# A change to a kernel

A Trainium2 kernel in Tile. Each change is traced through the code before it is run; then its result is given, and at the end why.

## The inputs

From the reference program:

~~~python
kernel_name = 'mk_conv_preact_d2_conv_nchw256_f8a961'
def setup_inputs(seed: int = 0):
    np.random.seed(seed)
    _w = jnp.asarray
    def _rec_inputs():
        import jax
        import jax.numpy as jnp
        _gk = jax.random.key(seed)
        x = -0.0002928 + 1 * jax.random.normal(jax.random.fold_in(_gk, 1), (4, 256, 64, 64), jnp.float32)
        return x
    x = _rec_inputs()
    def _L0_conv_setup():
        import jax, jax.numpy as jnp
        import numpy as np
        from jax import lax
        NUM_HEADS = 8
        HEAD_DIM = 32
        DIM = NUM_HEADS * HEAD_DIM
        SR = 2
        B, H, W = (4, 64, 64)
        key = jax.random.key(seed)
        ks = jax.random.split(key, 6)
        x = jax.random.normal(ks[0], (B, DIM, H, W), dtype=jnp.float32)
        Wq = jax.random.normal(ks[1], (DIM, DIM), dtype=jnp.float32) * (1.0 / np.sqrt(DIM))
        Wk = jax.random.normal(ks[2], (DIM, DIM, SR, SR), dtype=jnp.float32) * (1.0 / np.sqrt(DIM * SR * SR))
        Wv = jax.random.normal(ks[3], (DIM, DIM, SR, SR), dtype=jnp.float32) * (1.0 / np.sqrt(DIM * SR * SR))
        rel_h = jax.random.normal(ks[4], (1, NUM_HEADS, HEAD_DIM, 1, H // SR), dtype=jnp.float32)
        rel_w = jax.random.normal(ks[5], (1, NUM_HEADS, HEAD_DIM, W // SR, 1), dtype=jnp.float32)
        return {'x': x, 'Wq': Wq, 'Wk': Wk, 'Wv': Wv, 'rel_h': rel_h, 'rel_w': rel_w}
    _L0_conv_all = _L0_conv_setup()
    _L0_conv_in = {k: v for k, v in _L0_conv_all.items() if k in ('Wq', 'Wk', 'Wv', 'rel_h', 'rel_w', )}
    del _L0_conv_all
    def _L1_conv_setup():
        import jax, jax.numpy as jnp
        import numpy as np
        from jax import lax
        DIM = 256
        NUM_HEADS = 8
        AREA = 4
        HEAD_DIM = DIM // NUM_HEADS
        def _conv1x1(x, w, b):
            return jnp.einsum('bchw,oc->bohw', x, w) + b[None, :, None, None]
        def _dwconv7(x, w, b):
            y = lax.conv_general_dilated(x, w, window_strides=(1, 1), padding=[(3, 3), (3, 3)], dimension_numbers=('NCHW', 'OIHW', 'NCHW'), feature_group_count=x.shape[1])
            return y + b[None, :, None, None]
        key = jax.random.key(seed)
        ks = jax.random.split(key, 7)
        B, C, H, W = (4, DIM, 64, 64)
        x = jax.random.normal(ks[0], (B, C, H, W), dtype=jnp.float32)
        s = 0.02
        w_qkv = jax.random.normal(ks[1], (3 * C, C), dtype=jnp.float32) * s
        b_qkv = jnp.zeros((3 * C,), dtype=jnp.float32)
        w_pe = jax.random.normal(ks[2], (C, 1, 7, 7), dtype=jnp.float32) * s
        b_pe = jnp.zeros((C,), dtype=jnp.float32)
        w_proj = jax.random.normal(ks[3], (C, C), dtype=jnp.float32) * s
        b_proj = jnp.zeros((C,), dtype=jnp.float32)
        return {'x': x, 'w_qkv': w_qkv, 'b_qkv': b_qkv, 'w_pe': w_pe, 'b_pe': b_pe, 'w_proj': w_proj, 'b_proj': b_proj}
    _L1_conv_all = _L1_conv_setup()
    _L1_conv_in = {k: v for k, v in _L1_conv_all.items() if k in ('w_qkv', 'b_qkv', 'w_pe', 'b_pe', 'w_proj', 'b_proj', )}
    del _L1_conv_all
    return {
        "x": x,
        "L0_conv_Wq": _L0_conv_in["Wq"],
        "L0_conv_Wk": _L0_conv_in["Wk"],
        "L0_conv_Wv": _L0_conv_in["Wv"],
        "L0_conv_rel_h": _L0_conv_in["rel_h"],
        "L0_conv_rel_w": _L0_conv_in["rel_w"],
        "L1_conv_w_qkv": _L1_conv_in["w_qkv"],
        "L1_conv_b_qkv": _L1_conv_in["b_qkv"],
        "L1_conv_w_pe": _L1_conv_in["w_pe"],
        "L1_conv_b_pe": _L1_conv_in["b_pe"],
        "L1_conv_w_proj": _L1_conv_in["w_proj"],
        "L1_conv_b_proj": _L1_conv_in["b_proj"],
    }
~~~

## The kernel

This version passes the check below. Parts that the changes do not touch are left out, as marked.

~~~python
from collections import deque
from contextlib import ExitStack
import concourse.bass as bass
import concourse.tile as tile
from concourse import mybir
from concourse.masks import make_identity
from concourse._compat import with_exitstack
FP = mybir.dt.float32
I32 = mybir.dt.int32
AF = mybir.ActivationFunctionType
ALU = mybir.AluOpType
AX = mybir.AxisListType
P = 128
B, C, HH, WW = 4, 256, 64, 64
N = HH * WW
# ... lines 16 to 19 left out
RA = HH // NAREA
MK = 1024
NKT = MK // P
CH = 512
NCH = N // CH
RC = CH // WW
HALO = 3
# ... lines 27 to 39 left out
BLOCKS = [("A", b) for b in range(B)] + [("B", b) for b in range(B)]
UNITS = 2 * NCH
PHASES = -(-2 * len(BLOCKS) * UNITS * NKT // 3)
# ... lines 43 to 60 left out
):
# ... lines 62 to 69 left out
    xmid = [[dram.tile([P, CT, CH], FP, name=f"xmid_{b}_{c}") for c in range(NCH)] for b in range(B)]
    vala = [[dram.tile([4, HD, NH, 4 * TX, XT], FP, name=f"vala_{b}_{a}") for a in range(NAREA)] for b in range(B)]
    vals = [dram.tile([HH + 2 * HALO, TX, C, XT], FP, name=f"vals_{b}") for b in range(B)]
    conv = [dram.tile([C, HD, NY, WW // TX], FP, name=f"conv_{b}") for b in range(B)]
# ... lines 74 to 84 left out
    for c in range(NCH):
# ... lines 86 to 141 left out
    def at(g, j, f):
        g, j = g + int(j // NKT), int(j % NKT)
        plan.setdefault((g, j), []).append(f)
    side, quick, quick_at = deque(), deque(), [-9]
    now, last = [-1], len(BLOCKS) * UNITS * NKT
    phase = [0]
    upcoming, held = [], []
    def task(parts, f, *args, due, ready=None):
        side.append([parts, f(*args), False, ready, due * NKT])
    def task_at(step, parts, f, *args, due, ready=None, lag=1):
        expected = [step * 2 // 3 + 1 + lag, parts]
        upcoming.append(expected)
        def give():
            upcoming.remove(expected)
            task(parts, f, *args, due=due, ready=ready)
        at(0, step, give)
# ... lines 158 to 187 left out
    def pressure():
        total, most = 0, 0.0
        for parts, _, started, ready, due in sorted(side, key=lambda t: t[4]):
            if started or ready is None or ready():
                total += parts
                most = max(most, total / max((due - now[0]) / 1.5 - 1, 1))
# ... lines 194 to 243 left out
    def stats_of(key):
        if key not in stats:
            stats[key] = pool.tile([P, CT, NCH, 6], FP, tag="st", name=f"st_{key[0]}{key[1]}", bufs=2)
# ... lines 247 to 251 left out
    def plan_norm(key, g, j):
# ... lines 253 to 287 left out
        if key == ("A", 0):
            at(g - 1, 0, lambda: keep_busy(44))
        at(g, j, aggregate)
        at(g, j + (2 if g >= 0 else 1), lambda: soon(lambda: quietly(means, 4)))
        at(g, j + (6 if g >= 0 else 3), lambda: soon(lambda: quietly(variances, 10)))
# ... lines 293 to 313 left out
            accs[g] = pool.tile([P, 4, CH], FP, tag="acc", name="acc", bufs=2)
        return accs[g]
    def pair_of(h):
        return slice(2 * (h % 2), 2 * (h % 2) + 2)
    def acc_half(g, u):
        return acc_of(g).rearrange("p (l b) (u n) -> p u b l n", l=2, u=2)[:, u]
    def parts_of(f):
        full, half = (3 * f + 1) // 2, (3 * f // 2 + 1, 0) if f % 2 == 0 else (3 * f // 2, 1)
        return (full if full < last else None), (half if half[0] < last else None)
    def score_product(out, s, h, cols):
        g, j = divmod(s, NKT)
        rows, unit = slice(HD * h, HD * h + HD), units[g]
        return [
            T.matmul(
                out[n : n + WIDE], lhsT=unit[2]()[rows, unit[0], j * P + n : j * P + n + WIDE],
                rhs=unit[1]()[rows, cols], start=True, stop=True,
            )
            for n in range(0, P, WIDE)
        ]
    def scores(f):
        full, half = parts_of(f)
        a, b, c = [ps_banks(n, "s") for n in ((0, 1, 2) if f % 2 == 0 else (0, 2, 1))]
        every = slice(0, CH)
        def half_product(h):
            u = half[1]
            return score_product(
                c[:, h // 2, HC * (h % 2) : HC * (h % 2) + HC], half[0], h, slice(HC * u, HC * u + HC)
            )
        if half is not None:
            for h in (1, 3):
                for first in half_product(h):
                    first.then_inc(in_bank, 1)
                    tc.add_to_no_dep_group(f"first_{f}", first.ins)
                    tc.no_tile_sem_insts.add(first.ins.name)
                    bank_count[0] += 1
        for h in (0, 2, 1, 3):
            score_product((a, b)[h % 2][:, h // 2, :], full, h, every)
        if half is not None:
            second = [product for h in (0, 2) for product in half_product(h)]
            second[0].wait_op(in_bank, bank_count[0], "sem-ge")
            tc.declare_fence(second[0].ins, group=f"first_{f}")
        def exp_full(n):
            g, j = divmod(full, NKT)
            if j == 0:
                p = acc_of(g)[:, pair_of(n), :]
            else:
                p = pool.tile([P, 2, CH], FP, tag="p", name="p", bufs=PB)
            made_p[full, n] = p
            S.activation(p, (a, b)[n], AF.Exp, scale=SCALE)
        def exp_half():
            if half is None:
                return
            (g, j), u = divmod(half[0], NKT), half[1]
            if j == 0:
                p = acc_half(g, u)
            else:
                p = pool.tile([P, 2, CH], FP, tag="p", name="p", bufs=PB).rearrange("p b (l n) -> p b l n", l=2)
            made_p[half[0], 2 + u] = p
            S.activation(p, c.rearrange("p b (l n) -> p b l n", l=2), AF.Exp, scale=SCALE)
        return [lambda: exp_full(0), lambda: exp_full(1), exp_half]
    def weighted(s, av, u=None):
        g, j = divmod(s, NKT)
        unit, v = units[g], units[g][3]()
        for h in range(4):
            if u is None:
                out, rhs = av[HD * h : HD * h + HD, :], made_p[s, h % 2][:, h // 2, :]
            else:
                out = av[HD * h : HD * h + HD, HC * u : HC * u + HC]
                rhs = made_p[s, 2 + u][:, h // 2, h % 2, :]
            T.matmul(
                out, lhsT=v[:, j, unit[0] * P + HD * h : unit[0] * P + HD * h + HD], rhs=rhs,
                start=(j == 0 and not u), stop=(j == NKT - 1), skip_group_check=True,
            )
    def add_up(s, n):
        g = s // NKT
        p, acc = made_p[s, n], acc_of(g)
        to = acc[:, pair_of(n), :] if n < 2 else acc_half(g, n - 2)
        V.tensor_add(to, to, p)
    def divisors(g, *extra):
        dens[g] = ps_side("den") if g < len(units) - 1 else ps_banks(2, "den")[:, 0, :]
# ... lines 394 to 400 stand in the diff
                    dens[g][HD * h : HD * h + HD, :], lhsT=ones, rhs=p(h),
                    start=(n == 0), stop=(n == len(sets) - 1),
                )
    def divide(g, unit):
        den_sb = pool.tile([P, CH], FP, tag="cout", name="den_sb", bufs=2)
        few = pool.tile([P, 2, CH // HD], FP, tag="few", name="few", bufs=2)
        S.copy(den_sb, dens.pop(g))
        G.dma_start(few[:, 0, :], den_sb[0:P:HD, :].rearrange("h (q n) -> h q n", n=CH // HD))
        made = {}
        def reciprocals():
            rb = made["rb"] = pool.tile([P, CH], FP, tag="rb", name="rb", bufs=1)
            recs = dram.tile([4, CH], FP, tag="recs", name=f"recs_{g}", bufs=4)
            V.reciprocal(few[:, 1, :], few[:, 0, :])
            V.tensor_reduce(sums[:, :, g], few, AX.X, ALU.add)
            G.dma_start(recs.rearrange("h (q n) -> (h q) n", n=CH // HD), few[:, 1, :])
            for h in range(4):
                G.dma_start(rb[HD * h : HD * h + HD, :], recs[h : h + 1, :].to_broadcast([HD, CH]))
        def multiply():
            V.tensor_mul(unit[4]()[:, unit[0], :], avs.pop(g), made["rb"])
        end = len(units) - 1 - g
        at(*((g + 2, 0) if end > 2 else (g + 1, 6 if end == 2 else 5)), reciprocals)
# ... lines 422 to 428 stand in the diff
        return atts[key]
    def plan_a(b, u, prep):
        key = ("A", b)
        early = prep - (5 if b == 1 else 8 if b else 0)
        areas = {}
        seen = {}
        def look(c):
            seen[c] = first[c] if b == 0 else load_chunk(b, c, "xs")
        def add_stats(c, t):
            V.bn_stats(out=stats_of(key)[:, t, c, :], in_=seen[c][:, t, :])
        taps, fetched = {}, {}
        def load(a):
            fetched["a", a] = phase[0] if now[0] >= 0 else -4
            areas[a] = [first[2 * a + half] if b == 0 else load_chunk(b, 2 * a + half, "xa") for half in range(2)]
        def make_taps(a, n):
            t, i, half = n // 4, n // 2 % 2, n % 2
            if n == 0:
                h = pool.tile([P, CT, TA], FP, tag="h", name=f"taps_{b}_{a}", bufs=3)
                taps[a] = h.rearrange("p t (u w n) -> p t u w n", u=2, w=2)
            normalize(
                key,
                taps[a][:, t, i, :, P * half : P * half + P].rearrange("p w (i j) -> p w i j", j=32),
                areas[a][half].rearrange("p t (i u j w) -> p t u w i j", u=2, w=2, j=32)[:, t, i], t,
                b == 0 and a == 0 and half == 1,
            )
            if n == 7:
                areas.pop(a)
        def make_k(a, qd):
            if "k" not in taps:
                taps["k"] = k_tile(key)
            settle(("taps", b, a))
            k, ps = taps["k"], ps_side(f"k0ps_{b}_{a}_{qd}")[:, :256]
            for n in range(8):
                t, i, w = n // 4, n // 2 % 2, n % 2
                product(
                    ps, lhsT=wk0_sb[:, t, 2 * i + w, qd * P : (qd + 1) * P], rhs=taps[a][:, t, i, w],
                    start=(n == 0), stop=(n == 7),
                )
                if n % 2 and n < 7:
                    yield
            S.copy(k[:, qd, a * 256 : (a + 1) * 256], ps)
            rows = k[:, qd, a * 256 : (a + 1) * 256].rearrange("p (i j) -> p i j", j=32)
            V.tensor_add(rows, rows, relh_sb[:, qd : qd + 1, :].to_broadcast([P, 8, 32]))
            V.tensor_add(rows, rows, relw_sb[:, qd, 8 * a : 8 * a + 8].unsqueeze(2).to_broadcast([P, 8, 32]))
            if a == NAREA - 1:
                ks["A", b, qd] = k
        def make_v(a, m):
            if "v" not in taps:
                taps["v"] = v_tile(key)
            settle(("taps", b, a))
            v, ps = taps["v"], ps_side(f"v0ps_{b}_{a}_{m}")[:, :C]
            for n in range(8):
                t, i, w = n // 4, n // 2 % 2, n % 2
                product(
                    ps, lhsT=taps[a][:, t, i, w, m * P : (m + 1) * P], rhs=wv0_sb[:, t, 2 * i + w, :],
                    start=(n == 0), stop=(n == 7),
                )
                if n % 2 and n < 7:
                    yield
            S.copy(v[:, 2 * a + m, :], ps)
            if a == NAREA - 1 and m == 1:
                vs[key] = v
        for c in range(NCH):
            at(early + c // 2, 4 * (c % 2), lambda c=c: look(c))
            for t in range(CT):
                lag = (5 + 2 * t if b == 1 else 8 + 2 * t if b else 3)
                at(early + c // 2, 4 * (c % 2) + lag, lambda c=c, t=t: add_stats(c, t))
        plan_norm(key, early + (5 if b > 1 else 4), 3 if b > 1 else 4 if b else 1)
        for a in range(NAREA):
            g = prep + (1 + 3.6 * a if b == 1 else 0.05 + 3.7 * a if b else 6 + 2.2 * a)
            at(0, int(NKT * (g - 2.4)), lambda a=a: load(a))
            for n in range(8):
                at(0, (max(int(NKT * (g - 1.9)), 3) if b else int(NKT * (g - 1.6))) + n, lambda a=a, n=n: later(("taps", b, a), lambda: make_taps(a, n), after(key, fetched["a", a] + 4)))
            for n in range(2):
                if b == 0 and a and n:
                    held.append((4, make_k, a, n))
                else:
                    task_at(int(NKT * (g + 0.6 * n)), 4, make_k, a, n, due=min(g + 3.7, u) if a < 3 or not n else u + 0.3, ready=normed("taps", b, a))
                task_at(
                    int(NKT * (g + 0.6 * n + 1.2)), 4, make_v, a, n, due=min(g + 4.2, u - 0.2), ready=normed("taps", b, a)
# ... lines 509 to 534 left out
        def store_chunk(c):
            xc = xcs.pop(c)
            for t in range(CT):
                V.bn_stats(out=stats_of(("B", b))[:, t, c, :], in_=xc[:, t, :])
            nc.sync.dma_start(xmid[b][c], xc)
        for c in range(NCH):
            g = u + 2 * c
            at(g - 3, 4, lambda c=c: fetch(c))
            for t in range(CT):
                at(g - 2, 1 + 2 * t, lambda c=c, t=t: later(
                    ("hq", b, c), lambda: norm_chunk(c, t), after(key, fetched["q", c] + 5), True
                ))
            for qd in range(2):
                task_at(NKT * (g - 2) + 4, 2, make_q, c, qd, due=g - 0.3, ready=normed("hq", b, c))
            at(g + 3, 0, lambda c=c: load_residual(c))
            at(g + 4, 1, lambda c=c: add_residual(c))
            at(g + 4, 2, lambda c=c: store_chunk(c))
# ... lines 552 to 561 left out
    def plan_b(b, u):
        key = ("B", b)
# ... lines 564 to 572 left out
        def make_k(a, qd, half):
            settle(("hs", b, a))
            if qd == 0 and half == 0:
                kvs["k"] = k_tile(("B", b, a))
# ... lines 577 to 588 left out
            if qd == 1 and half == 1:
                ks["B", b, a] = k
# ... lines 591 to 593 left out
        def make_v(a, n):
            if n == 0:
                kvs["v"] = v_tile(("B", b, a))
# ... lines 597 to 601 left out
            if n == 3:
                vs["B", b, a] = v
        def make_q(c, qd):
# ... lines 605 to 617 left out
            if qd == 1:
                qs["B", b, c] = q
        for a in range(NAREA):
            g = u + 4 * a
            at(g - 6, 3, lambda a=a: load(a))
            for t in range(CT):
                at(g - 5, 2 + 3 * t, lambda a=a, t=t: later(("hs", b, a), lambda: norm(a, t), after(key, since[a] + 6), True))
            for n in range(4):
                task_at(
                    NKT * (g - 4) + 1 + 4 * n, 2, make_k, a, n // 2, n % 2, due=g - 0.4, ready=normed("hs", b, a)
                )
            for n in range(4):
                at(g - 4, 3 + 2 * n, lambda a=a, n=n: load_v(a, n))
                at(g - 2, 1 + 2 * n, lambda a=a, n=n: make_v(a, n))
        for c in range(NCH):
            for qd in range(2):
                task_at(
                    NKT * (u + 2 * c - 2) + 1, 2, make_q, c, qd, due=u + 2 * c - 0.5, ready=normed("hs", b, c // 2)
# ... lines 636 to 641 left out
            need(convolved, b)
            if t == 0:
                rest[c] = chunk_tile(f"cv_{b}_{c}")
            cv = rest[c]
            for y in range(c * RC, (c + 1) * RC):
                n, r = y // TY, TY - 1 - y % TY
                nc.sync.dma_start(
                    cv[:, t, :].rearrange("p (f r x) -> p r f x", f=TX, r=RC)[:, y - c * RC],
                    conv[b][t * P : (t + 1) * P, r * TX : (r + 1) * TX, n, :],
                )
        def by_column(a):
            return a.rearrange("p (f q) -> p q f", f=TX)
        def add_conv(c):
            cv, att = rest[c], atts["B", b, c]
            for t in range(CT):
                V.scalar_tensor_tensor(
                    by_column(cv[:, t, :]), by_column(cv[:, t, :]), bpe_sb[:, t : t + 1],
                    att[:, t, :].rearrange("p (q f) -> p q f", f=TX), ALU.add, ALU.add,
                )
        def project(c, to):
            cv, ps = rest[c], ps_side(f"ops_{b}_{c}_{to}")
            for t in range(CT):
                product(
                    ps, lhsT=wp_sb[:, t, to * P : (to + 1) * P], rhs=cv[:, t, :], start=(t == 0), stop=(t == CT - 1)
                )
                if t == 0:
                    yield
            xm = made_x[c]
            x_to = xm[:, to, :].rearrange("p (q f) -> p q f", f=TX)
            V.scalar_tensor_tensor(x_to, by_column(ps), bproj_sb[:, to : to + 1], x_to, ALU.add, ALU.add)
            if to == 1:
                rest.pop(c)
                nc.sync.dma_start(ov[b][:, :, c * CH : (c + 1) * CH], made_x.pop(c))
        whole = {}
        def shift_last(c):
            x = whole[c] = chunk_tile(f"x_{b}_{c}")[:, 0, :]
            S.activation(
                x.rearrange("p (q f) -> p q f", f=TX), by_column(rest[c][:, 1, :]), AF.Identity, bias=bpe_sb[:, 1:2]
            )
        def add_last(c):
            att = atts["B", b, c][:, 0, :].rearrange("p (q f) -> p q f", f=TX)
            V.scalar_tensor_tensor(att, by_column(rest[c][:, 0, :]), bpe_sb[:, 0:1], att, ALU.add, ALU.add)
        def project_last(c):
            xm, att, unit = made_x[c], att_of(("B", b, c)), len(units) - 1
            den, av = dens.pop(unit), avs.pop(unit)
            ps = [ps_banks(n, f"ops{n}")[:, 0, :] for n in range(CT)]
            rb = pool.tile([P, CH], FP, tag="p", name="rb", bufs=PB)
            halves, every = [slice(0, HC), slice(HC, CH)], slice(0, CH)
            terms = [(1, whole[c], every), (1, att[:, 1, :HC], halves[0])]
            terms += [(0, att[:, 0, :], every), (1, att[:, 1, HC:], halves[1])]
            for n, (t, rhs, cols) in enumerate(terms):
                if n % 2:
                    V.reciprocal(rb[:, cols], den[:, cols])
                    V.tensor_mul(rhs, av[:, cols], rb[:, cols])
                elif n:
                    to_multiply.pop()()
                    add_last(c)
                for to in range(CT):
                    for i in range(4):
                        rows = slice(HD * i, HD * i + HD)
                        T.matmul(
                            ps[to][rows, cols], lhsT=wp_sb[:, t, to * P + HD * i : to * P + HD * i + HD], rhs=rhs,
                            start=(n == 0), stop=(n > 1), skip_group_check=True,
                        )
            unused = pool.tile([P, 2, CH], FP, tag="p", name="unused", bufs=PB)
            for n, row in enumerate((den, rb)):
                S.activation(unused[:, n, :], row, AF.Copy, accum_out=sums[:, n, unit:])
            for cols in halves:
                for to in range(CT):
                    V.scalar_tensor_tensor(
                        xm[:, to, cols], ps[to][:, cols], bproj_sb[:, to : to + 1], xm[:, to, cols], ALU.add, ALU.add
                    )
                    nc.sync.dma_start(
                        ov[b][:, to, c * CH + cols.start : c * CH + cols.stop], xm[:, to, cols]
                    )
            within = pool.tile([P, 2 * len(units)], FP, tag="p", name="within", bufs=PB)
            V.tensor_scalar(within, sums.rearrange("p k g -> p (k g)"), LIMIT, None, ALU.is_le)
            least = pool.tile([P, 1], FP, tag="least", name="least", bufs=1)
            V.tensor_reduce(least, within, AX.X, ALU.min)
            count = ps_side("count")[0:1, 0:1]
# ... lines 722 to 728 stand in the diff
                at(g - 2, 4, lambda c=c: load_residual(c))
                at(g - 2, 7, lambda c=c: shift_last(c))
                at(g - 1, 3, lambda c=c: project_last(c))
                continue
            for t in range(CT):
                at(g - 2, 5 + 3 * t, lambda c=c, t=t: load_rest(c, t))
            at(g - 1, 6, lambda c=c: load_residual(c))
            at(g, j, lambda c=c: add_conv(c))
            for to in range(CT):
# ... lines 738 to 744 stand in the diff
                n % 2,
                lambda n=n: need(qs, ("B", b, n // 2))[:, n % 2, :],
                lambda n=n: need(ks, ("B", b, n // 4)),
                lambda n=n: need(vs, ("B", b, n // 4)),
                lambda n=n: att_of(("B", b, n // 2)),
            )
            for n in range(UNITS)
        ]
    def plan_zeros(g):
        def zeros():
            width = vals[0][0].rearrange("f c x -> (f c x)").shape[0] // P
            zero = pool.tile([P, max(3 * width, BY * BX * C // P)], FP, tag="rows", name="zero", bufs=2)
            V.memset(zero, 0.0)
            flat = bands.rearrange("k y x c -> (k y x c)").rearrange("(p n) -> p n", p=P)
            nc.sync.dma_start(flat, zero[:, : flat.shape[1]])
            for b in range(B):
                for lo, hi in ((0, HALO), (HALO + HH, HH + 2 * HALO)):
                    nc.sync.dma_start(
                        vals[b][lo:hi].rearrange("r f c x -> (r f c x)").rearrange("(p n) -> p n", p=P),
                        zero[:, : (hi - lo) * width],
                    )
        def taps():
            tap = pool.tile([NTAP, C], FP, tag="cout", name="tap", bufs=2)
            nc.sync.dma_start(tap, wpe.rearrange("c k -> k c"))
            for n in range(7):
                nc.sync.dma_start(
                    bands[:, TY - 1 : TY + 6, TX + 5 - n, :].rearrange("k y c -> y k c"),
                    tap[n : n + 43 : 7, :].rearrange("y (k c) -> y k c", c=TC),
                )
        made = {}
        def matrices(k, dcs):
            if k not in made:
                made[k] = pool.tile([NP, 2, TY, TX * TC], FP, tag="band", name=f"made_{k}", bufs=2)
            band = made[k]
            for dc in dcs:
                p = NP // 2 * (dc // 2 % 2) + dc % 2
                nc.sync.dma_start(
                    band[p : p + 2 * (TY + 6) - 1 : 2, dc // 4],
                    bass.AP(
                        tensor=bands.tensor, offset=bands.offset + (k * BY * BX + TX + 5 - dc) * TC,
                        ap=[[BX * TC, TY + 6], [BX * TC, TY], [1, TX * TC]],
                    ),
                )
        def keep(k):
            nc.sync.dma_start(mats[k], made.pop(k))
        at(g, 0, zeros)
        at(g, 4, taps)
        for k in range(C // TC):
            for n in range(TX + 6):
                at(g + 1, 6 * k + n, lambda k=k, n=n: matrices(k, [n]))
            at(g + 1, 6 * k + 11, lambda k=k: keep(k))
    stored, convolved, written = {}, {}, [-9, -9]
    def plan_values(b, c, start):
        made = {}
        def load():
            made["at"] = phase[0]
            made["h"] = chunk_tile(f"hv_{b}_{c}")
            nc.sync.dma_start(made["h"], xmid[b][c])
        def norm(t):
            normalize(("B", b), made["h"][:, t, :], made["h"][:, t, :], t)
        def values(t):
            vout = pool.tile([P, RC, TX, XT], FP, tag="vout", name=f"vout_{b}_{c}_{t}", bufs=2)
            written.append(phase[0])
            V.memset(vout[:, :, :, 0], 0.0)
            V.memset(vout[:, :, :, 1 + WW // TX :], 0.0)
            settle(("hv", b, c))
            h = made["h"]
            ps = ps_side(f"vals_ps_{b}_{c}_{t}")
            for tt in range(CT):
                product(
                    ps, lhsT=wqkv_sb[:, tt, 2, t * P : (t + 1) * P], rhs=h[:, tt, :],
                    start=(tt == 0), stop=(tt == CT - 1),
                )
                if tt == 0:
                    yield
            S.activation(
                vout[:, :, :, 1 : 1 + WW // TX], ps.rearrange("p (r x f) -> p r f x", r=RC, f=TX), AF.Identity,
                bias=bqkv_sb[:, 2, t : t + 1],
            )
            for n in range(2):
# ... lines 825 to 838 left out
        at(0, when - 5, load)
        for t in range(CT):
            at(0, when + 5 + t, lambda t=t: later(("hv", b, c), lambda: norm(t), after(("B", b), made["at"] + 6), True))
        for t in range(CT):
            task_at(
                when + 7, 2, values, t, due=start + 4,
                ready=lambda: written[-2] + 4 <= phase[0] and normed("hv", b, c)(), lag=1 + 4 * t,
            )
    loaded, begun_conv = {}, set()
    shares = deque((b, k) for b in range(B) for k in range(C // TC))
    def load_share():
# ... lines 850 to 854 left out
        for c in range(NCH):
# ... lines 856 to 880 left out
        ps = ps_side(f"conv_ps_{b}_{n}")
        for k in range(2):
            band, xs, _ = loaded.pop((b, 2 * n + k))
            for i in range(2):
                for half in range(2):
                    for m in range(4):
                        T.matmul(
                            ps[HD * m : HD * m + HD, (2 * k + i) * size : (2 * k + i + 1) * size].rearrange(
                                "p (y x) -> p y x", y=NY
                            ),
                            lhsT=band[:, half].rearrange("p y (x c) -> p (y x) c", c=TC)[:, :, 4 * i + m],
                            rhs=xs[:, half, :, 4 * i + m, : WW // TX], start=(half == 0), stop=(half == 1),
                        )
            if k == 0:
                load_share()
                yield
        out = pool.tile([P, 4, size], FP, tag="cout", name=f"cout_{b}_{n}", bufs=2)
        S.copy(out.rearrange("p i y -> p (i y)"), ps)
        nc.sync.dma_start(
            conv[b][16 * n : 16 * n + 16].rearrange("(i c) m y x -> (c m) i (y x)", i=4), out
        )
        load_share()
        if n == C // 16 - 1:
            convolved[b] = True
        yield
    def plan_conv(b, n, start):
        when = int(start * NKT)
        if n == 0:
            at(0, when - 8, lambda: begun_conv.add(b))
        def chained():
            return all(k in loaded and loaded[k][2] + 6 <= phase[0] for k in ((b, 2 * n), (b, 2 * n + 1)))
        task_at(when, 2, convolve, b, n, due=start + 2.5, ready=chained, lag=5)
    units = []
    for i, (layer, b) in enumerate(BLOCKS):
        u = i * UNITS
        if layer == "A":
            units += plan_a(b, u, u - UNITS)
            plan_norm(("B", b), u + UNITS + 2, 3)
        else:
            units += plan_b(b, u)
    plan_zeros(2)
    for b in range(B):
        for c in range(NCH):
            plan_values(b, c, (18.4, 43.8, 52.2, 68.3)[b] + (1.7, 0.95, 1.4, 3.1)[b] * c)
        for n in range(C // 16):
            plan_conv(b, n, (33, 52, 71, 94)[b] + (1.17, 1.17, 1.2, 1.17)[b] * n)
    def do(g, j):
        for f in plan.pop((g, j), []):
            f()
    for g, j in sorted(k for k in plan if k[0] < 0):
        do(g, j)
        while side:
            advance()
    engines = mybir.EngineType
    ctx.enter_context(
        tc.manual_schedule(engines={engines.PE, engines.Activation, engines.DVE, engines.Pool, engines.SP})
    )
    final = len(units) - 1
    av_of, weights_left, sums_left, opened = {}, {}, {}, set()
    to_add, to_divide = deque(), deque()
    def accumulate(s, u):
        g = s // NKT
        if g not in weights_left:
            av_of[g] = psum.tile([P, CH], FP, tag=banks[0], name="av", bufs=1)
            weights_left[g] = 2 * NKT
        weighted(s, av_of[g], u)
        weights_left[g] -= 2 if u is None else 1
        if weights_left[g] <= 2 * (NKT - 1):
            opened.add(g)
    def evict(g, count=False):
        if weights_left[g] == 0 and g in av_of:
            if count:
                copies[0] += 1
                return
            avs[g] = pool.tile([P, CH], FP, tag="av", name="av_sb", bufs=2)
            S.copy(avs[g], av_of.pop(g))
    def add_ready():
        for _ in range(len(to_add)):
            s, n = to_add.popleft()
            g = s // NKT
# ... lines 961 to 967 stand in the diff
                to_divide.append(g)
    def side_parts(budget):
        if not side or not choose():
            return 0
        mine, done = side[0], 0
        while done < budget and side and side[0] is mine:
            advance()
            done += 1
        return done
    def boundary(parts):
        return next((n for n in range(1, len(parts)) if parts[n][0] // NKT != parts[0][0] // NKT), 0)
    for parts, g, *args in held:
        task(parts, g, *args, due=0.6)
    f = step = 0
    before, credit = [], 0.0
    while f < PHASES or before or plan or side or quick or norms_left or to_add or to_divide:
        now[0], phase[0] = step, f
        exps = scores(f) if f < PHASES else [lambda: None] * 3
        mine = []
        if f < PHASES:
            full, half = parts_of(f)
            mine = sorted(([half] if half else []) + [(full, None)], key=lambda b: b[0])
        due = bool(to_divide)
        exps[0]()
        add_ready()
        due = bool(to_divide) if f >= PHASES else due
        exps[1]()
        cut = boundary(before)
        for s, u in before[:cut]:
            accumulate(s, u)
        if cut:
            copies[0] += 1
        _, rate = pressure()
        parts = done_den = 0
        wanted = credit + max(min(supply(), 2.0), min(rate, 2.0))
        bare = cut and not begun() and not due and f < PHASES and rate <= 1.5 and (wanted < 0.8 or not choose())
        if cut and not bare:
            evict(before[0][0] // NKT)
        exps[2]()
        if bare:
            evict(before[0][0] // NKT)
            banks.reverse()
            credit = min(wanted, 0.5)
        elif due and not begun():
# ... lines 1012 to 1018 stand in the diff
            quick.popleft()()
            quick_at[0] = f
        else:
            if rate > 2:
                parts = side_parts(4)
            elif rate > 1.5 or due or f >= PHASES or wanted >= (0.8 if cut else 1.5):
                parts = side_parts(2)
            elif begun() and side[0][0] % 2:
                parts = side_parts(1)
            elif boundary(mine):
                parts = side_parts(2) if wanted >= 0.9 else 0
            elif wanted >= 0.5 and not cut or begun():
                parts = side_parts(1)
            credit = max(-0.5, min(wanted - parts, 0.5))
        for s, u in before[cut:]:
            accumulate(s, u)
        add_ready()
        if f >= PHASES:
            side_parts(2)
        if quick and f >= PHASES:
            quick.popleft()()
        while step < -(-3 * (f + 1) // 2):
            do(*divmod(step, NKT))
            step += 1
        for _ in range(3):
            load_share()
        if before:
            evict(before[-1][0] // NKT, True)
        work = max(parts, done_den)
        force = f >= PHASES or f < 20 or pressure()[0] <= 4
        while norms_left and (force or busy(work, 0.75) <= 0.3 + 0.1 * len(norms_left)) and norm_next():
            copies[0] += 1
            force = f >= PHASES
        behind[0], copies[0] = min(busy(work), 0.4), 0
        if before:
            evict(before[-1][0] // NKT)
        before = mine
        to_add.extend((s, n) for s, u in mine for n in ((0, 1) if u is None else (2 + u,)))
        f += 1
class PairUnit:
    def __init__(self, group, qd, s):
        self.group, self.qd, self.s = group, qd, s
@with_exitstack
def general_path(
    ctx: ExitStack,
    tc: tile.TileContext,
    x: bass.AP,
    wq0: bass.AP,
    wk0: bass.AP,
    wv0: bass.AP,
    relh: bass.AP,
    relw: bass.AP,
    wqkv: bass.AP,
    bqkv: bass.AP,
    wpe: bass.AP,
    bpe: bass.AP,
    wproj: bass.AP,
    bproj: bass.AP,
    out: bass.AP,
):
    nc = tc.nc
    V, S, G, T = nc.vector, nc.scalar, nc.gpsimd, nc.tensor
    const = ctx.enter_context(tc.tile_pool(name="gconst", bufs=1))
    pool = ctx.enter_context(tc.tile_pool(name="gwork", bufs=1))
    psum = ctx.enter_context(tc.tile_pool(name="gpsum", bufs=1, space=bass.MemoryType.PSUM))
    xv = x.rearrange("b (t p) n -> b p t n", p=P)
    ov = out.rearrange("b (t p) n -> b p t n", p=P)
    def load_x(b):
        tiles = []
        for a in range(NAREA):
            xt = pool.tile([P, CT, TA], FP, tag="x", name=f"x_{a}", bufs=5)
            nc.sync.dma_start(xt, xv[bass.ds(b, 1)].rearrange("o p t n -> p (o t) n")[:, :, a * TA : (a + 1) * TA])
            tiles.append(xt)
        return tiles
    wq0_sb = const.tile([P, CT, C], FP, name="wq0_sb")
    wk0_sb = const.tile([P, CT, 4, C], FP, name="wk0_sb")
    wv0_sb = const.tile([P, CT, 4, C], FP, name="wv0_sb")
    wqkv_sb = const.tile([P, CT, 3, C], FP, name="wqkv_sb")
    wp_sb = const.tile([P, CT, C], FP, name="wp_sb")
    S.dma_start(wk0_sb, wk0.rearrange("(t p) k o -> p t k o", p=P))
# ... lines 1099 to 1384 left out
    def layer1(b, xs, st):
# ... lines 1386 to 1424 left out
        def make_pad(a, t):
# ... lines 1426 to 1429 left out
            for lo in range(r0, r1, 8):
# ... lines 1431 to 1439 left out
                at = lo - (a * RA - HALO)
                S.activation(
                    pad[:, at : at + hi - lo, HALO : HALO + WW],
# ... lines 1443 to 1465 left out
        def finish(a, half):
# ... lines 1467 to 1471 left out
            for to in range(CT):
                ps = ps_small(f"ops_{a}_{half}_{to}")
                for t in range(CT):
                    T.matmul(
                        ps, lhsT=wp_sb[:, t, to * P : (to + 1) * P], rhs=accs[a, t][:, cols],
                        start=(t == 0), stop=(t == CT - 1),
                    )
                V.scalar_tensor_tensor(
                    o[:, to, :], ps, bproj_sb[:, to : to + 1], xs[a][:, to, cols], ALU.add, ALU.add
# ... lines 1481 to 1521 left out
    with tc.For_i(0, B, 1) as b:
# ... lines 1523 to 1537 left out
):
# ... lines 1539 to 1541 left out
    given = {
        "x": np.asarray(x).reshape(B, C, N),
# ... lines 1544 to 1561 left out
    args.append(nc.dram_tensor("out_0", (B, C, N), FP, kind="ExternalOutput").ap())
# ... lines 1563 to 1565 left out
    return np.asarray(r.results[0]["out_0"]).reshape(B, C, HH, WW)
~~~

## The check

Each version is built for the chip and then run in the instruction-level simulator with its race detector on. The run must end, and the outputs must be finite and agree with the reference within bounds. A version can fail by a data race, a semaphore race, a deadlock, NaN or inf, wrong values, a read of memory that it has not written, or a refusal by the build. The simulator fills memory that was never written with NaN and refuses most reads of bytes that still belong to an earlier tile. Tile gives a tile its slot at its first write; tiles of one tag take their slots in the order in which the code first writes them, while other ready work may be reordered; a deadlock over slots is found when the kernel is built.

## Change 1, to the kernel above

~~~diff
--- before.py
+++ after.py
@@ -394,7 +394,7 @@
         acc = accs.pop(g)
         sets = [lambda h: acc[:, 2 * (h % 2) + h // 2, :]] + [lambda h, s=s: made_p[s, h % 2][:, h // 2, :] for s in extra]
         if extra:
-            sets[:2] = sets[1::-1]
+            sets[:3] = sets[1:3] + sets[:1]
         for n, p in enumerate(sets):
             for h in range(4):
                 T.matmul(
@@ -422,7 +422,7 @@
         if end == 1:
             to_multiply.append(multiply)
         else:
-            at(g + 2, 7 if end > 5 else 6 if end > 2 else 1, multiply)
+            at(g + 2, 7 if end > 5 else 6 if end > 2 else 3, multiply)
     def att_of(key):
         if key not in atts:
             atts[key] = pool.tile([P, CT, CH], FP, tag="att", name="att_" + "_".join(map(str, key)), bufs=1)
@@ -722,7 +722,7 @@
             T.matmul(count, lhsT=least, rhs=ones[:, 0:1], start=True, stop=True)
             V.tensor_scalar(bad, count, -1.0, float(P), ALU.mult, ALU.add)
         for c in range(NCH):
-            g, j = (u + 2 * c + 4, 1) if b < B - 1 or c < NCH - 2 else (u + 2 * c + 3, 2)
+            g, j = (u + 2 * c + 4, 1) if b < B - 1 or c < NCH - 2 else (u + 2 * c + 3, 3)
             if b == B - 1 and c == NCH - 1:
                 for t in range(CT):
                     at(g - 2, 2 + t, lambda c=c, t=t: load_rest(c, t))
@@ -738,7 +738,7 @@
                 late = b == B - 1 and c == NCH - 2
                 task_at(
                     NKT * g + j + (0 if late else 2), 2, project, c, to,
-                    due=g + (2.2 if b < B - 1 else 0.6 + 0.3 * to if late else 3), lag=0,
+                    due=g + (2.2 if b < B - 1 else 0.8 + 0.1 * to if late else 3), lag=0,
                 )
         return [
             (
@@ -961,7 +961,7 @@
             if s % NKT and g not in opened:
                 to_add.append((s, n))
                 continue
-            if s % NKT and s < last - 2:
+            if s % NKT and s not in (last - 4, last - 2, last - 1):
                 add_up(s, n)
             sums_left[g] = sums_left.get(g, 2 * NKT) - 1
             if sums_left[g] == 0:
@@ -1012,7 +1012,7 @@
             done_den = 1
             copies[0] += 1
             g = to_divide.popleft()
-            divisors(g, *([last - 2, last - 1] if g == final else []))
+            divisors(g, *([last - 4, last - 2, last - 1] if g == final else []))
             if g < final:
                 divide(g, units[g])
         elif quick and not begun() and not cut and f < PHASES and f > quick_at[0] + 2:
~~~

### Trace

1. The hunks, in diff order.
 - `divisors`: with `extra`, the order of the operand list `sets` changes. These are PE reads of `acc` and of tag-`p` tiles, into a PSUM den bank.
 - `divide`: `multiply` for `end` 2 moves from (g + 2, 1) to (g + 2, 3). It writes an `att` tile.
 - `plan_b`: for b = 3 and c = 6 or 7, j goes from 2 to 3. This moves `add_conv` and the late `project` tasks.
 - `project` late `due`: 0.6 + 0.3·to becomes 0.8 + 0.1·to.
 - `add_ready`: the skipped steps become last-4, last-2 and last-1.
 - Final `divisors` call: gets `last - 4` as an extra.

2. Do the new denominators exist under the right keys? `BLOCKS` has 8 entries and `UNITS` is 16, so `last` = 8·16·8 = 1024 and `PHASES` = 683. By `parts_of`, f = 680 gives full 1020 and half (1021, 0). f = 681 gives full 1022 and half (1021, 1). f = 682 gives full 1023, and its half is step 1024, so None. Steps 1020, 1022 and 1023 are therefore full steps with keys `made_p[s, 0]` and `made_p[s, 1]`, which `made_p[s, h % 2]` needs. Step 1021 is halved and is not an extra. The names are right.

3. Is each term counted once? `sets` starts as [acc, 1020, 1022, 1023]. `sets[1:3] + sets[:1]` makes it [1020, 1022, acc, 1023], a permutation of four. `start` falls on n = 0 and `stop` on n = 3, and each h writes its own 32-row quadrant, so one head's start leaves the others' bits alone. In `add_ready`, 1017, 1018, 1019 and both halves of 1021 are added, 1016 seeds `acc`, and the three extras are skipped. `sums_left` is still decremented for all 16 entries. The sum is complete.

4. Do the tag-`p` slots suffice? The tiles of 1020 now live until the final `divisors`. From 1020 on, the first writes are 2 + 1 (f = 680), 2 + 1 (f = 681) and 2 (f = 682): eight tiles, six of which are held for the den matmuls. Formerly five came from 1022 on, four of them held. The value of `PB` is in the left-out lines, so this cannot be settled. It stays a possible slot deadlock.

5. Where does the moved `multiply` land? `len(units)` = 128, so `end == 2` means g = 125, and the call becomes `at(127, 3, multiply)`. Block B, b = 3 has u = 112, so unit 125 is n = 13: chunk 13 // 2 = 6, half 13 % 2 = 1. `V.tensor_mul(unit[4]()[:, unit[0], :], ...)` writes `atts["B", 3, 6][:, 1, :]`.

6. Where does its reader land? For c = 6, `c < NCH - 2` is 6 < 6, false, so g = 112 + 12 + 3 = 127 and j = 3. `at(g, j, lambda c=c: add_conv(c))` is also (127, 3). Before the change the writer was at (127, 1) and the reader at (127, 2), in the right order.

7. Which runs first within one key? `plan.setdefault((g, j), []).append(f)` keeps append order, and `for f in plan.pop((g, j), [])` runs it. `add_conv(6)` is appended while `plan_b(3, 112)` executes, before the main loop. `multiply` is appended inside `divide(125)`, reached only from the main loop through `to_divide`. So the list holds `add_conv(6)` ahead of `multiply(125)` whatever the phase of `divide`.

8. Does anything else fill that half first? Half 0 comes from unit 124: `end` is 3, so its `multiply` is at (126, 6), which creates the tile and writes `[:, 0, :]`. Half 1 has only unit 125's `multiply` as its writer. `add_conv` loops `for t in range(CT)` and at t = 1 reads `att[:, t, :]`. Both are Vector instructions, and DVE is listed in `tc.manual_schedule`, so the program order stands. Tracked dependencies turn the later `multiply` into a write after the read; they cannot make it precede. The read meets bytes this tile never wrote, left by an earlier use of the slot or by nothing.

9. Other chunks: for b < 3, chunk c has its second unit at u + 2c + 1, with `multiply` at (u + 2c + 3, 7) and `add_conv` at (u + 2c + 4, 1), which is later. Chunk 7 uses `to_multiply` and `project_last`, untouched. The two `due` values only change priority among side tasks.

10. Weighing: the denominator regrouping is sound. The slot demand of step 4 is only possible as a fault, since `PB` is unseen. The read of `att[:, 1, :]` for chunk 6 ahead of its only writer is certain on every schedule. The forecast is that the simulator refuses a read of memory this tile has not written.

Verdict before the run: it reads memory that it has not written, or goes out of bounds (chance of passing: 4 in 100).

### Result

The version read memory that it had not written, or went out of bounds.

~~~text
RuntimeError: Attempt to read data for sbuf tensor att_B_3_6_38374 (id: 3338) accessed memory that's potentially conflicting with
  - att_B_3_5_37877 (line 428, id: 3295)
~~~

## Trying a fix

Steps 7 and 8 found this fault. `att_B_3_6_38374` (id 3338) is the tile `add_conv(6)` reads; its unwritten half still holds `att_B_3_5_37877` (line 428, id 3295), under one `bufs=1` tag. The repair must put `multiply` before (127, 3); (127, 2) leaves `add_conv` and its projections where the change wants them.

~~~diff
--- before.py
+++ after.py
@@ -423,5 +423,5 @@
             to_multiply.append(multiply)
         else:
-            at(g + 2, 7 if end > 5 else 6 if end > 2 else 3, multiply)
+            at(g + 2, 7 if end > 5 else 6 if end > 2 else 2, multiply)
     def att_of(key):
         if key not in atts:
~~~

Unit 125 now writes half 1 at step 1018, after its reciprocals at 1014 and before `add_conv(6)` at 1019, so both halves are written first. The `rb` tile is next wanted at 1021. The slot risk of step 4 looks closed, because a slot deadlock would have stopped the build before this simulated read. What remains is a fault hidden in the later tail, such as a race in the regrouped denominator; that weighs little. Chance of passing: 88 in 100.

The patched version passed the check.

The patch cures the fault: the writer at (127, 2) now precedes the reader at (127, 3); the patched version was not run on a chip. The cause says "must put `multiply` before (127, 3)", but moving `add_conv` and its `project` tasks later, at the `g, j` line, would also put the write first. One of `multiply`'s two steps of delay is given up: steps 1017 and 1018 both run in phase 678, so the step of delay that is left does not move it to a later phase. The regrouping and `due` hunks were not tested alone.

## Why change 1 failed

The rule that decides this comes from the code: callbacks under one plan key run in append order, and a callback planned before the main loop precedes one appended while it runs. Before the change the keys differed, (127, 1) for the writer and (127, 2) for the reader, so append order did not matter.

A chip would be harmed: the code itself issues the read before the write, so chunk 6 would get chunk 5's attention in channels 128 to 255 (not run).

The trace in hindsight. The forecast was right. Steps 5 to 8 decided it and hold. One side remark is false: step 9 says the two `due` values only change priority, but `pressure()` also divides by `due - now[0]`, and its rate sets how many side parts a phase runs and enters `bare`; besides, only the value for `to` = 0 changes, from 0.6 to 0.8, while the one for `to` = 1 stays at 0.9. That does not touch the fault. Step 8 left open whether the bytes came from an earlier tile or nothing; the message settles that as an earlier tile's. Step 4 rested on the unseen `PB`: its eight tiles, six of them held, recount correctly. The patched version keeps the same three extras and passed, so that doubt did not become a build deadlock. Step 9 covered b < 3 but not b = 3 with c below 6. For c up to 4 the keys are (u + 2c + 3, 7) and (u + 2c + 4, 1), as for b < 3; c = 5 is written at (125, 6) and read at (126, 1). All are ordered.

To carry over. When a change moves callbacks in a plan keyed by step, compute the writer's and the reader's keys for every unit, the special last ones included. The writer's key must not be the later one; if they are equal, find which one is appended first, since one appended while the loop runs comes after one planned beforehand.
